# Longer edge-loop body, first feature chunks loaded ahead of the branch, reordered start of the node phase

A Trainium2 kernel in raw Bass, reviewed for correctness before it was run.

## The reference

~~~python
import numpy as np
import jax
import jax.numpy as jnp
def _softmax(x, axis=-1):
    return jax.nn.softmax(x, axis=axis)
def _gelu(x):
    return jax.nn.gelu(x, approximate=True)
def _silu(x):
    return jax.nn.silu(x)
def _sigmoid(x):
    return jax.nn.sigmoid(x)
def _layernorm(x, axis=-1, eps=1e-05):
    m = jnp.mean(x, axis=axis, keepdims=True)
    v = jnp.var(x, axis=axis, keepdims=True)
    return (x - m) / jnp.sqrt(v + eps)
def _scatter_add(tgt, idx, src, axis=0):
    return tgt.at[idx].add(src)
def _segment_sum(src, seg, n):
    return jax.ops.segment_sum(src, seg, n)
kernel_name = 'mk_gnn_resnorm_d1_gnn_r8_3ff2d0'
def setup_inputs(seed: int=0):
    np.random.seed(seed)
    _w = jnp.asarray
    def _rec_inputs():
        import jax
        import jax.numpy as jnp
        _gk = jax.random.key(seed)
        x = -0.0003713 + 1 * jax.random.normal(jax.random.fold_in(_gk, 1), (6250, 128), jnp.float32)
        _s = jax.random.randint(jax.random.fold_in(_gk, 2), (50000,), 0, 6250, jnp.int32)
        _d = jax.random.randint(jax.random.fold_in(_gk, 3), (50000,), 0, 6250, jnp.int32)
        _loop = jnp.arange(6250, dtype=jnp.int32)
        src = jnp.concatenate([_s, _d, _loop])
        dst = jnp.concatenate([_d, _s, _loop])
        _o = jnp.argsort(dst, stable=True)
        src = src[_o]
        dst = dst[_o]
        edge_attr_5 = 0.000254407 + 0.99978 * jax.random.normal(jax.random.fold_in(_gk, 11), (106250, 5), jnp.float32)
        return (x, src, dst, edge_attr_5)
    x, src, dst, edge_attr_5 = _rec_inputs()
    def _L0_gnn_setup():
        import jax, jax.numpy as jnp
        import numpy as np
        N_NODES = 12500
        N_EDGES = 200000
        D_IN = 128
        D_MSG = 128
        D_HID = 128
        D_EDGE = 5
        D_CAT = D_IN + D_MSG
        D_U1, D_U2, D_OUT = (214, 172, 128)
        def _leaky(x):
            return jax.nn.leaky_relu(x, negative_slope=0.01)
        key = jax.random.key(seed)
        ks = jax.random.split(key, 12)
        def kaiming(k, shape):
            fan_in = shape[1]
            gain = np.sqrt(2.0 / (1.0 + 0.01 ** 2))
            return jax.random.normal(k, shape, dtype=jnp.float32) * (gain / np.sqrt(fan_in))
        x = jax.random.normal(ks[0], (N_NODES, D_IN), dtype=jnp.float32)
        edge_index = jax.random.randint(ks[1], (2, N_EDGES), 0, N_NODES, dtype=jnp.int64)
        edge_attr = jax.random.normal(ks[2], (N_EDGES, D_EDGE), dtype=jnp.float32)
        return {'x': x, 'edge_index': edge_index, 'edge_attr': edge_attr, 'Wm1': kaiming(ks[3], (D_HID, D_EDGE)), 'bm1': jnp.zeros((D_HID,), jnp.float32), 'Wm2': kaiming(ks[4], (D_HID, D_HID)), 'bm2': jnp.zeros((D_HID,), jnp.float32), 'Wm3': kaiming(ks[5], (D_MSG, D_HID)), 'bm3': jnp.zeros((D_MSG,), jnp.float32), 'ln_g': jnp.ones((D_CAT,), jnp.float32), 'ln_b': jnp.zeros((D_CAT,), jnp.float32), 'Wu1': kaiming(ks[6], (D_U1, D_CAT)), 'bu1': jnp.zeros((D_U1,), jnp.float32), 'Wu2': kaiming(ks[7], (D_U2, D_U1)), 'bu2': jnp.zeros((D_U2,), jnp.float32), 'Wu3': kaiming(ks[8], (D_OUT, D_U2)), 'bu3': jnp.zeros((D_OUT,), jnp.float32)}
    _L0_gnn_all = _L0_gnn_setup()
    _L0_gnn_in = {k: v for k, v in _L0_gnn_all.items() if k in ('Wm1', 'bm1', 'Wm2', 'bm2', 'Wm3', 'bm3', 'ln_g', 'ln_b', 'Wu1', 'bu1', 'Wu2', 'bu2', 'Wu3', 'bu3')}
    del _L0_gnn_all
    return {'x': x, 'src': src, 'dst': dst, 'edge_attr_5': edge_attr_5, 'L0_gnn_Wm1': _L0_gnn_in['Wm1'], 'L0_gnn_bm1': _L0_gnn_in['bm1'], 'L0_gnn_Wm2': _L0_gnn_in['Wm2'], 'L0_gnn_bm2': _L0_gnn_in['bm2'], 'L0_gnn_Wm3': _L0_gnn_in['Wm3'], 'L0_gnn_bm3': _L0_gnn_in['bm3'], 'L0_gnn_ln_g': _L0_gnn_in['ln_g'], 'L0_gnn_ln_b': _L0_gnn_in['ln_b'], 'L0_gnn_Wu1': _L0_gnn_in['Wu1'], 'L0_gnn_bu1': _L0_gnn_in['bu1'], 'L0_gnn_Wu2': _L0_gnn_in['Wu2'], 'L0_gnn_bu2': _L0_gnn_in['bu2'], 'L0_gnn_Wu3': _L0_gnn_in['Wu3'], 'L0_gnn_bu3': _L0_gnn_in['bu3']}
def reference(x, src, dst, edge_attr_5, L0_gnn_Wm1, L0_gnn_bm1, L0_gnn_Wm2, L0_gnn_bm2, L0_gnn_Wm3, L0_gnn_bm3, L0_gnn_ln_g, L0_gnn_ln_b, L0_gnn_Wu1, L0_gnn_bu1, L0_gnn_Wu2, L0_gnn_bu2, L0_gnn_Wu3, L0_gnn_bu3):
    import jax
    import jax.numpy as jnp
    def _L0_gnn_ref(x, edge_index, edge_attr, Wm1, bm1, Wm2, bm2, Wm3, bm3, ln_g, ln_b, Wu1, bu1, Wu2, bu2, Wu3, bu3):
        import jax, jax.numpy as jnp
        import numpy as np
        N_NODES = 12500
        N_EDGES = 200000
        D_IN = 128
        D_MSG = 128
        D_HID = 128
        D_EDGE = 5
        D_CAT = D_IN + D_MSG
        D_U1, D_U2, D_OUT = (214, 172, 128)
        def _leaky(x):
            return jax.nn.leaky_relu(x, negative_slope=0.01)
        h = _leaky(edge_attr @ Wm1.T + bm1)
        h = _leaky(h @ Wm2.T + bm2)
        msg = h @ Wm3.T + bm3
        dst = edge_index[1]
        aggr = jax.ops.segment_sum(msg, dst, num_segments=x.shape[0])
        cat = jnp.concatenate([x, aggr], axis=-1)
        mu = jnp.mean(cat, axis=-1, keepdims=True)
        var = jnp.mean((cat - mu) ** 2, axis=-1, keepdims=True)
        nrm = (cat - mu) * jax.lax.rsqrt(var + 1e-05) * ln_g + ln_b
        u = _leaky(nrm @ Wu1.T + bu1)
        u = _leaky(u @ Wu2.T + bu2)
        return u @ Wu3.T + bu3
    edge_index = jnp.stack([src, dst])
    x = _layernorm(x + _L0_gnn_ref(x, edge_index, edge_attr_5, L0_gnn_Wm1, L0_gnn_bm1, L0_gnn_Wm2, L0_gnn_bm2, L0_gnn_Wm3, L0_gnn_bm3, L0_gnn_ln_g, L0_gnn_ln_b, L0_gnn_Wu1, L0_gnn_bu1, L0_gnn_Wu2, L0_gnn_bu2, L0_gnn_Wu3, L0_gnn_bu3), axis=-1)
    return x
_drawn_inputs = setup_inputs
def setup_inputs(seed=0):
    import zlib
    import numpy as np
    out = dict(_drawn_inputs(seed))
    spreads = {'L0_gnn_bm1': (0.0, 0.1),
     'L0_gnn_bm2': (0.0, 0.1),
     'L0_gnn_bm3': (0.0, 0.1),
     'L0_gnn_ln_g': (1.0, 0.2),
     'L0_gnn_ln_b': (0.0, 0.1),
     'L0_gnn_bu1': (0.0, 0.1),
     'L0_gnn_bu2': (0.0, 0.1),
     'L0_gnn_bu3': (0.0, 0.1)}
    factors = {}
    for name, (base, spread) in spreads.items():
        noise = np.random.default_rng([zlib.crc32(name.encode()), seed]).standard_normal(out[name].shape)
        drawn = base * np.exp(spread * noise) if base else spread * noise
        out[name] = jnp.asarray(drawn.astype(out[name].dtype))
    for name, factor in factors.items():
        out[name] = (out[name] * factor).astype(out[name].dtype)
    return out
~~~

## The kernel before

This version passed the check below.

Parts that the change does not touch are left out, as marked.

~~~python
import concourse.bass as bass
from concourse import mybir
from contextlib import ExitStack
import numpy as np
F32 = mybir.dt.float32
F32R = mybir.dt.float32r
BF16 = mybir.dt.bfloat16
I32 = mybir.dt.int32
ALU = mybir.AluOpType
ACT = mybir.ActivationFunctionType
AX = mybir.AxisListType
NODES, EDGES, D, DE = 6250, 106250, 128, 5
U1, U2 = 214, 172
P = 128
GT = 4
GE = GT * P
PIECE = 8192
PIECES = -(-EDGES // PIECE)
EPAD = PIECES * PIECE
GROUPS = EPAD // GE
TILES = EPAD // P
R = DE + 1
K54 = 9 * R
PC = R * PIECE // P
CHUNK = 2048
CG = CHUNK // GE
BODY = 2 * CG
TURNS = GROUPS // BODY
PG = PIECE // GE
W = D + 1
WH = D + 2
WL = WH + D
WIN = 64
NT = -(-NODES // P)
LASTROWS = NODES - (NT - 1) * P
ST = 4
SUPERS = -(-NT // ST)
H1, H2 = U1 // 2, U2 // 2
NB = 7
SLOPE = 0.01
EPS = 1e-5
def gnn_kernel(nc, ea, dst_t, dst_g, x, wm1, wm1t, bm1, wm2t, bm2, wm3t, bm3, ln_g, ln_b,
               wu1t, bu1, wu2t, bu2, wu3t, bu3, out):
    ctx = ExitStack()
    with ctx:
        def sb(name, shape, dt=F32):
            return ctx.enter_context(nc.sbuf_tensor(name, shape, dt))
        def sem(name):
            return ctx.enter_context(nc.semaphore(name))
        parts_dram = nc.dram_tensor("parts_dram", [PIECES, K54, PIECE], BF16)
        wparts_dram = nc.dram_tensor("wparts_dram", [3 * R, 2 * D], BF16)
        meta_dram = nc.dram_tensor("meta_dram", [3, GROUPS], I32)
        ps = ctx.enter_context(nc.psum_tensor("ps", [P, 8, 512], F32))
# ... lines 54 to 60 left out
        wpart = sb("wpart", [R, 3, 2, D], BF16)
        w54 = sb("w54", [K54, 2, D], BF16)
        w2t = sb("w2t", [D, D])
        w3t = sb("w3t", [D, D])
# ... lines 65 to 88 left out
        dst_rel = sb("dst_rel", [P, TILES])
        a54 = sb("a54", [K54, 2, CHUNK], BF16)
        shared = sb("shared", [P, 4, 2, GE])
        h1, relu2 = (shared[:, n, :, :] for n in range(2))
        h2 = shared[:, 2:4, :, :].rearrange("p a b e -> p (a b) e")
        h2_parts = sb("h2_parts", [P, 4, GT, WL], F32R)
        onehot = sb("onehot", [P, 2, GE], F32R)
        acc = sb("acc", [P, 2, NT, W])
        shift = sb("shift", [P, NT, W])
# ... lines 98 to 115 left out
        o_sb = sb("o_sb", [P, 2, ST, D])
        gdst = shift[0:GROUPS // 2, :, :].rearrange("p a b -> p (a b)")[:, 0:2 * GE].bitcast(I32)\
            .rearrange("p (a e) -> p a e", a=2)
        node_iota = shift[:, :, :].rearrange("p a b -> p (a b)")[:, 0:NT * P]
# ... lines 120 to 124 left out
        ea_in = sem("ea_in")
        dst_in = sem("dst_in")
        consts = sem("consts")
        pool_ident = sem("pool_ident")
# ... lines 129 to 132 left out
        parts_ready = sem("parts_ready")
        parts_out = sem("parts_out")
        wparts_out = sem("wparts_out")
        meta_step = sem("meta_step")
# ... lines 137 to 141 left out
        acc_zero = sem("acc_zero")
        chunk_in = [sem(f"chunk_in{n}") for n in range(2)]
        s1_done = sem("s1_done")
        h1_ready = sem("h1_ready")
        s2_done = sem("s2_done")
        relu2_ready = sem("relu2_ready")
        h2_ready = sem("h2_ready")
# ... lines 149 to 166 left out
        edges_done = sem("edges_done")
        shift_in = [sem(f"shift_in{n}") for n in range(2)]
        agg_ready = sem("agg_ready")
        a1_done = sem("a1_done")
# ... lines 171 to 188 left out
        y_ready = sem("y_ready")
        ybn_ready = sem("ybn_ready")
        yrstd_step = sem("yrstd_step")
        rstd_ready = sem("rstd_ready")
        yrstd_ready = sem("yrstd_ready")
        out_ready = sem("out_ready")
        out_stored = [sem(f"out_stored{n}") for n in range(2)]
        N_WEIGHTS, N_LATE = 5, 14
        def node_steps(eng, step, first, last):
            lo, hi = 3, 9
            for s in range(first, lo):
                step(s, s % 2, lambda q, s=s: 0 <= s + q < SUPERS, s)
            with eng.Fori(0, (hi - lo) // 2) as i:
                for j in range(2):
                    step(2 * i + lo + j, (lo + j) % 2, lambda q: True, None)
            for s in range(hi, last + 1):
                step(s, s % 2, lambda q, s=s: 0 <= s + q < SUPERS, s)
        def tiles_of(s, q, static):
            return ST if static is None or static + q < SUPERS - 1 else NT - ST * (SUPERS - 1)
        def from_tile(s, q):
            return (s + q) * ST
        block = ctx.enter_context(nc.Block())
        @block.sync
        def _(sp):
            sp.dma_start(ea_sb[:, :], ea[0]).then_inc(ea_in, 16)
            sp.dma_start(gdst[:, :, :], dst_g.rearrange("p (a e) -> p a e", a=2)).then_inc(dst_in, 16)
            sp.dma_start(dst_sb[:, :], dst_t).then_inc(dst_in, 16)
            def store_parts(q):
                sp.wait_ge(parts_ready, q + 1)
                for p in range(3):
                    rows = parts_dram[bass.ds(q, 1), 3 * R * p:3 * R * (p + 1), :]
                    sp.dma_start(rows.rearrange("q (rep r) n -> (q rep) (r n)", rep=3)
                                 .rearrange("rep (x c) -> x rep c", x=P),
                                 ea_part[:, p, :].unsqueeze(1).to_broadcast([P, 3, PC])).then_inc(parts_out, 16)
            def load_piece(q):
                sp.dma_start(ea_sb[:, :], ea[bass.ds(q, 1), :, :].rearrange("q p c -> (q p) c")).then_inc(ea_in, 16)
            sp.wait_ge(meta_step, 6)
            sp.dma_start(meta_dram.ap().rearrange("k (p a) -> p k a", a=2), gmeta[:, :, :]).then_inc(meta_out, 16)
            store_parts(0)
            load_piece(1)
            sp.wait_ge(meta_out, 16)
            sp.dma_start(base_b[:, :], meta_dram[0, :].partition_broadcast(P)).then_inc(meta_in, 16)
            sp.dma_start(meta_row[:, :], meta_dram[1:3, :].rearrange("(a k) g -> a (k g)", a=1)).then_inc(meta_in, 16)
            def load_late():
                for dst, src in [
                    (w3t[:, :], wm3t), (bm3b[:, :], bm3.partition_broadcast(P)),
                    (wu1[:, :, :], wu1t.rearrange("(a p) m -> p a m", p=P)),
                    (wu2[:, :, :], wu2t.rearrange("(a p) m -> p a m", p=H1)),
                    (wu3[:, :, :], wu3t.rearrange("(a p) m -> p a m", p=H2)),
                    (bu3b[:, :], bu3.partition_broadcast(P)),
                ]:
                    sp.dma_start(dst, src).then_inc(late_in, 16)
                for dst, src, rows in [(lng, ln_g, P), (lnb, ln_b, P), (bu1c, bu1, H1), (bu2c, bu2, H2)]:
                    sp.dma_start(dst[:, :], src.rearrange("(a p) -> p a", p=rows),
                                 allow_slow_non_contiguous=True).then_inc(late_in, 16)
            def load_x(n):
                a, b = n * (NT // 3), (n + 1) * (NT // 3)
                sp.dma_start(x_sb[:, a:b, :], x[a * P:b * P, :].rearrange("(t p) f -> p t f", p=P)).then_inc(late_in, 16)
                if n == 2:
                    sp.wait_ge(x_zero, 1)
                    sp.dma_start(x_sb[0:LASTROWS, NT - 1, :], x[(NT - 1) * P:NODES, :]).then_inc(late_in, 16)
            sp.wait_ge(flag_ready, 1)
            general = sp.value_load(flag[0:1, 0:1], min_val=0, max_val=1)
            with sp.If(general < 1):
                def load_chunk(q, k, free):
                    if free:
                        sp.wait_ge(s2_done, q * PG + CG * (k - 1))
                    sp.dma_start(a54[:, k % 2, :], parts_dram[bass.ds(q, 1), :, k * CHUNK:(k + 1) * CHUNK]
                                 .rearrange("q r n -> (q r) n")).then_inc(chunk_in[k % 2], 16)
                def feed(q, first, store, load):
                    sp.wait_ge(parts_out, 48 * (q + 1))
                    load_chunk(q, 0, not first)
                    load_chunk(q, 1, not first)
                    load_chunk(q, 2, True)
                    load_chunk(q, 3, True)
                    if store:
                        store_parts(q + 1)
                    if load:
                        load_piece(q + 2)
                feed(0, True, True, True)
                load_late()
                feed(1, False, True, True)
                load_x(0)
                with sp.Fori(2, PIECES - 2) as q:
                    feed(q, False, True, True)
                feed(PIECES - 2, False, True, False)
                load_x(1)
                feed(PIECES - 1, False, False, False)
                load_x(2)
            with sp.Else():
                load_late()
                for n in range(3):
                    load_x(n)
                with sp.Fori(1, PIECES - 1) as q:
                    store_parts(q)
                    load_piece(q + 1)
                store_parts(PIECES - 1)
                sp.wait_ge(parts_out, 48 * PIECES)
                with sp.Fori(0, PIECES) as q:
                    with sp.Fori(0, PIECE // P) as k:
                        sp.wait_ge(g_s2_done, q * (PIECE // P) + k + 1)
                        sp.dma_start(a54[:, 0, 0:P], parts_dram[bass.ds(q, 1), :, bass.ds(k * P, P)]
                                     .rearrange("q r n -> (q r) n")).then_inc(g_tile_in, 16)
            sp.wait_ge(edges_done, 1)
            for n, (a, b) in enumerate([(0, 2 * ST), (2 * ST, NT)]):
                lo = max(a, 1)
                sp.dma_start(shift[0:WIN, lo:b, :], acc[WIN:P, 1, lo - 1:b - 1, :]).then_inc(shift_in[n], 16)
                sp.dma_start(shift[WIN:P, a:b, :], acc[0:WIN, 1, a:b, :]).then_inc(shift_in[n], 16)
            for s in range(SUPERS):
                t0 = s * ST * P
                sp.wait_ge(out_ready, s + 1)
                if s < SUPERS - 1:
                    sp.dma_start(out[t0:t0 + ST * P, :].rearrange("(t p) f -> p t f", p=P), o_sb[:, s % 2, :, :])\
                        .then_inc(out_stored[s % 2], 16)
                else:
                    sp.dma_start(out[t0:NODES, :], o_sb[0:LASTROWS, s % 2, 0, :]).then_inc(out_stored[s % 2], 16)
            sp.wait_ge(out_stored[0], 16 * ((SUPERS + 1) // 2))
            sp.wait_ge(out_stored[1], 16 * (SUPERS // 2))
        @block.scalar
        def _(act):
            act.dma_start(w1n[:, 0:DE], wm1).then_inc(weights_in, 16)
            act.dma_start(w1n[:, DE:R], bm1.rearrange("(p a) -> p a", a=1)).then_inc(weights_in, 16)
            act.dma_start(w1t[0:DE, :], wm1t).then_inc(weights_in, 16)
# ... lines 312 to 318 left out
            act.wait_ge(wparts_out, 16)
            act.dma_start(w54[:, :, :].rearrange("k h n -> k (h n)"),
                          wparts_dram.ap().partition_broadcast(3)).then_inc(w54_in, 16)
            act.wait_ge(flag_ready, 1)
            general = act.value_load(flag[0:1, 0:1], min_val=0, max_val=1)
            with act.If(general < 1):
# ... lines 325 to 327 left out
                def second_relu(g, j):
                    act.wait_ge(s2_done, g + 1)
                    act.activation(relu2[:, j % 2, :], ps[:, 2 + j % 2, :], ACT.Relu, scale=1.0 - SLOPE)\
                        .then_inc(relu2_ready, 1)
                def high_part(g, j):
                    act.wait_ge(h2_ready, g + 1)
                    act.activation(h2_parts[:, j % 4, :, 0:D], h2[:, j % 4, :].rearrange("p (t f) -> p t f", t=GT),
                                   ACT.Copy).then_inc(hi_ready, 1)
                def act_edge_step(s, j, peeled, last=False):
                    if not peeled:
                        for value in (s - 1, s - 2, s + 1):
                            act.compute_val(value)
                    if not (peeled and s < 2) and not (last and s - 2 >= GROUPS):
                        second_relu(s - 2, (j - 2) % BODY)
                    if not (peeled and s < 3):
                        high_part(s - 3, (j - 3) % BODY)
                    if not last:
                        first_relu(s, j)
                for j in range(BODY):
                    act_edge_step(j, j, True)
                with act.Fori(1, TURNS) as i:
                    for j in range(BODY):
                        act_edge_step(i * BODY + j, j, False)
                for j in range(3):
                    act_edge_step(GROUPS + j, j, True, True)
            with act.Else():
                with act.Fori(0, TILES) as t:
# ... lines 355 to 361 left out
            def copy_aggT(s, q, static):
                nt = tiles_of(s, q, static)
                act.wait_ge(a1_done, s + q + 1)
                if static is None or static + q >= 1:
                    act.wait_ge(a2_done, s + q)
                act.activation(aggT[:, 0:nt * P], ps[:, 0, 0:nt * P], ACT.Copy).then_inc(aggT_ready, 1)
            def scale_nrmT(s, static):
                n = tiles_of(s, 0, static) * P
                if static is None or static >= 1:
                    act.wait_ge(u1_done, 2 * s)
                for h in range(2):
# ... lines 373 to 375 left out
            def add_bias(s, static, done, read, z, bank, bias, rows, ready):
                n = tiles_of(s, 0, static) * P
                for h in range(2):
                    act.wait_ge(done, 2 * s + h + 1)
                    if static is None or static >= 1:
                        act.wait_ge(read, 2 * s + h - 1)
                    act.activation(z[:, h, 0:n], ps[0:rows, bank + h, 0:n], ACT.Identity, bias=bias[:, h:h + 1])\
# ... lines 383 to 396 left out
            def finish(s, q, par, static):
# ... lines 398 to 407 left out
                last.then_inc(out_ready, 1)
            def act_step(s, par, has, static):
                if has(0):
                    scale_nrmT(s, static)
# ... lines 412 to 425 left out
        def _(pool):
            pool.memset(b2row[:, :], 0.0).then_inc(b2row_zero, 1)
            pool.iota(iota[:, :], pattern=[[1, P]], base=0, channel_multiplier=0,
                      allow_small_or_imprecise_dtypes=True).then_inc(consts, 1)
            pool.memset(zero_pc[:, :], 0.0).then_inc(split_step, 1)
            def split_quarter(q, n, first):
                pool.wait_ge(split_step, 3 * q + n + 1)
                if n == 0:
                    pool.wait_ge(ea_in, 16 * (q + 1))
                    if not first:
                        pool.wait_ge(parts_out, 48 * q)
                    pool.tensor_tensor(ea_part[:, 0, :], ea_sb[:, :], zero_pc[:, :], ALU.add).then_inc(split_step, 1)
                elif n == 1:
# ... lines 439 to 441 left out
                else:
                    pool.tensor_tensor(ea_part[:, 2, :], ea_sb[:, :], ea_part[:, 1, :], ALU.subtract).then_inc(parts_ready, 1)
            def split_piece(q, first):
                for n in range(4):
                    split_quarter(q, n, first)
# ... lines 447 to 474 left out
            with pool.Else():
                pool.iota(node_iota, pattern=[[1, NT * P]], base=0, channel_multiplier=0,
                          allow_small_or_imprecise_dtypes=True).then_inc(g_iota, 1)
                with pool.Fori(1, PIECES) as q:
                    split_piece(q, False)
# ... lines 480 to 491 left out
            def scales(n, nt, b, ready, step, used, used_per, used_from, mv_, r, m, done):
# ... lines 493 to 495 left out
                pool.tensor_tensor(r[:, b, 0:nt], mv_[:, 0:nt, 1], eps[:, 0:nt], ALU.add).then_inc(step, 1)
                pool.tensor_scalar(m[:, b, 0:nt], mv_[:, 0:nt, 0], -1.0, None, ALU.mult).then_inc(step, 1)
                pool.wait_ge(step, 3 * n + 2)
                pool.tensor_tensor(r[:, b, 0:nt], r[:, b, 0:nt], half[:, 0:nt], ALU.pow).then_inc(step, 1)
                pool.wait_ge(step, 3 * n + 3)
                pool.tensor_tensor(m[:, b, 0:nt], m[:, b, 0:nt], r[:, b, 0:nt], ALU.mult).then_inc(done, 1)
            def pool_step(s, par, has, static):
                if has(-1):
                    scales(s - 1, tiles_of(s, -1, static), 1 - par, ystats_ready, yrstd_step, out_ready, 1,
# ... lines 505 to 512 left out
        def _(dve):
            dve.wait_ge(dst_in, 32)
            dve.tensor_reduce(gmin[:, :], gdst[:, :, :], AX.X, ALU.min).then_inc(meta_step, 1)
            dve.tensor_reduce(gmax[:, :], gdst[:, :, :], AX.X, ALU.max).then_inc(meta_step, 1)
            dve.wait_ge(meta_step, 2)
            dve.tensor_scalar(gmeta[:, 0, :], gmin[:, :], -WIN, None, ALU.bitwise_and).then_inc(meta_step, 1)
            dve.tensor_scalar(gpar[:, :], gmin[:, :], 6, 1, ALU.logical_shift_right, ALU.bitwise_and)
            dve.tensor_scalar(ghalf[:, :], gmin[:, :], 7, None, ALU.logical_shift_right).then_inc(meta_step, 1)
            dve.wait_ge(meta_step, 4)
            dve.tensor_tensor(gmeta[:, 2, :], gmax[:, :], gmeta[:, 0, :], ALU.subtract).then_inc(meta_step, 1)
# ... lines 523 to 539 left out
            dve.wait_ge(meta_step, 7)
            dve.tensor_scalar(flag[:, :], span_max[:, :], float(P), None, ALU.is_ge).then_inc(flag_ready, 1)
            dve.tensor_tensor(dst_rel[:, :].rearrange("p (g t) -> p g t", t=GT),
                              dst_sb[:, :].rearrange("p (g t) -> p g t", t=GT),
# ... lines 544 to 554 left out
            with dve.If(general < 1):
# ... lines 556 to 558 left out
                def make_onehot(g, j):
                    dve.tensor_tensor(onehot[:, j % 2, :].rearrange("p (t n) -> p t n", n=P),
                                      iota[:, :].unsqueeze(1).to_broadcast([P, GT, P]),
                                      dst_rel[:, bass.ds(g * GT, GT)].unsqueeze(2).to_broadcast([P, GT, P]),
                                      ALU.is_equal).then_inc(onehot_ready, 1)
                def window(g):
                    slot = dve.value_load(meta_row[0:1, bass.ds(g, 1)], min_val=0, max_val=2 * NT - 1)
                    return acc[:, :, :, :].rearrange("p a b c -> p (a b) c")[:, bass.ds(slot, 1), :]\
                        .rearrange("p a c -> p (a c)")
                def add_high(g, j, peeled, dst):
                    if not (peeled and g < 1):
                        dve.wait_ge(acc_done, g)
                    dve.tensor_tensor(dst, ps[:, 4 + j % 4, 0:W], dst, ALU.add).then_inc(acc_hi_done, 1)
# ... lines 572 to 575 left out
                LAG = 5
                def dve_edge_step(s, j, peeled, last=False):
                    if not peeled:
                        for value in (s - LAG, s - LAG + 1, s):
                            dve.compute_val(value)
                    adds = not (peeled and s < LAG)
                    if adds:
                        dst = window(s - LAG)
                        dve.wait_ge(s3_done, s - LAG + 1)
                    if not (peeled and s < 3) and not (last and s - 3 >= GROUPS):
                        make_onehot(s - 3, (j - 3) % BODY)
                    if adds:
                        add_high(s - LAG, (j - LAG) % BODY, peeled, dst)
                    if not (peeled and s < 1) and not (last and s - 1 >= GROUPS):
                        second_leaky(s - 1, (j - 1) % BODY)
                    if adds:
                        add_low(s - LAG, (j - LAG) % BODY, dst)
                for j in range(BODY):
                    dve_edge_step(j, j, True)
                with dve.Fori(1, TURNS) as i:
                    for j in range(BODY):
                        dve_edge_step(i * BODY + j, j, False)
                for j in range(LAG):
                    dve_edge_step(GROUPS + j, j, True, True)
                dve.wait_ge(acc_done, GROUPS)
            with dve.Else():
                dve.wait_ge(g_iota, 1)
                with dve.Fori(0, TILES) as t:
                    dve.wait_ge(g_relu2_ready, t + 1)
                    leaky_sum(h2[:, 0, 0:P], ps[:, 1, 0:P], relu2[:, 0, 0:P]).then_inc(g_h2_ready, 1)
                    for w in range(NB):
                        n = t * NB + w
                        dve.tensor_scalar(onehot[:, :, :].rearrange("p a b -> p (a b)")[:, 0:NB * P],
                                          node_iota[:, w * NB * P:(w + 1) * NB * P],
                                          dst_sb[:, bass.ds(t, 1)], None, ALU.is_equal).then_inc(g_onehot, 1)
                        dve.wait_ge(g_s3_done, n + 1)
                        for bank, (a, b) in enumerate([(0, 3), (3, 6), (6, NB)]):
                            dst = acc[:, 0, w * NB + a:w * NB + b, :]
                            last = dve.tensor_tensor(
                                dst, ps[:, 2 + bank, 0:(b - a) * WH].rearrange("p (a c) -> p a c", c=WH)[:, :, 0:W],
                                dst, ALU.add)
                        last.then_inc(g_acc_done, 1)
                        dve.wait_ge(g_acc_done, n + 1)
            dve.memset(shift[0:WIN, 0, :], 0.0).then_inc(edges_done, 1)
            dve.wait_ge(late_in, 16 * N_LATE)
            dve.wait_ge(shift_in[0], 32)
            dve.wait_ge(edges_done, 1)
            def gather(s, q, par, static):
                nt = tiles_of(s, q, static)
                t0 = from_tile(s, q)
                b = 1 - par
                if static is not None and static + q == 2:
                    dve.wait_ge(shift_in[1], 32)
                if static is None or static + q >= 2:
                    dve.wait_ge(a1_done, s + q - 1)
                dve.tensor_tensor(agg[:, b, 0:nt, :], acc[:, 0, bass.ds(t0, nt), :], shift[:, bass.ds(t0, nt), :],
                                  ALU.add).then_inc(agg_ready, 1)
            def x_stats(s, q, static):
                nt = tiles_of(s, q, static)
                t0 = from_tile(s, q)
                if static is None or static + q >= 1:
                    dve.wait_ge(stats_ready, s + q)
                for t in range(nt):
                    dve.bn_stats(bn[:, t, 0:6], x_sb[:, bass.ds(t0 + t, 1), :].rearrange("p a f -> p (a f)"))
            def messages(s, q, par, static):
                nt = tiles_of(s, q, static)
                b = par
                dve.wait_ge(a2_done, s + q + 1)
                dve.wait_ge(agg_ready, s + q + 1)
                if static is None or static + q >= 2:
                    dve.wait_ge(nrm_ready, 2 * (s + q - 1))
                if static is None or static + q >= 1:
                    dve.wait_ge(rstd_ready, s + q)
                for t in range(nt):
                    last = dve.scalar_tensor_tensor(out=msg[:, b, t, :], in0=bm3b[:, :], scalar=agg[:, b, t, D:W],
                                                    in1=ps[:, 0, t * P:(t + 1) * P], op0=ALU.mult, op1=ALU.add)
                last.then_inc(msg_ready, 1)
# ... lines 653 to 661 left out
            def mlp_leaky(s, static, z_ready, read, read_per, u, z, ready):
                n = tiles_of(s, 0, static) * P
                for h in range(2):
                    if h == 0 and (static is None or static >= 1):
                        dve.wait_ge(read, read_per * s)
                    dve.wait_ge(z_ready, 2 * s + h + 1)
                    leaky(u[:, h, 0:n], z[:, h, 0:n]).then_inc(ready, 1)
            def residual(s, q, par, static):
                nt = tiles_of(s, q, static)
                b = 1 - par
                dve.wait_ge(u3_done, s + q + 1)
                dve.wait_ge(xb_ready, s + q + 1)
                if static is None or static + q >= 2:
                    dve.wait_ge(out_ready, s + q - 1)
                dve.tensor_tensor(y[:, b, 0:nt, :], ps[:, 7, 0:nt * P].rearrange("p (t f) -> p t f", f=D),
                                  xb[:, b, 0:nt, :], ALU.add).then_inc(y_ready, 1)
                if static is None or static + q >= 1:
                    dve.wait_ge(yrstd_ready, s + q)
                dve.wait_ge(y_ready, s + q + 1)
                for t in range(nt):
                    last = dve.bn_stats(ybn[:, t, :], y[:, b, t, :])
                last.then_inc(ybn_ready, 1)
            def y_moments(s, q, par, static):
                nt = tiles_of(s, q, static)
                for t in range(nt):
                    last = dve.bn_aggr(ymv[:, t, :], ybn[:, t, :])
                last.then_inc(ystats_ready, 1)
            def dve_step(s, par, has, static):
                if has(-1):
                    residual(s, -1, par, static)
                    dve.wait_ge(ybn_ready, s)
                if has(2):
                    x_stats(s, 2, static)
                if has(-1):
                    y_moments(s, -1, par, static)
                if has(0):
                    mlp_leaky(s, static, z1_ready, u2_done, 2, u1, z1, u1_ready)
                if has(2):
                    messages(s, 2, par, static)
                    dve.wait_ge(bn_ready, s + 3)
                if has(3):
                    gather(s, 3, par, static)
                if has(2):
                    moments(s, 2, par, static)
                if has(0):
                    mlp_leaky(s, static, z2_ready, u3_done, 1, u2, z2, u2_ready)
            node_steps(dve, dve_step, -3, SUPERS)
        @block.tensor
        def _(pe):
            pe.wait_ge(weights_in, 16 * N_WEIGHTS)
            pe.matmul(ps[0:R, 7, 0:D], w1n[:, :], w2t[:, :], start=True, stop=True).then_inc(lin_mm, 1)
            pe.wait_ge(w54_in, 16)
            pe.wait_ge(flag_ready, 1)
            general = pe.value_load(flag[0:1, 0:1], min_val=0, max_val=1)
            with pe.If(general < 1):
                def layer1(g, j, turn):
                    if j % CG == 0:
                        pe.wait_ge(chunk_in[j // CG], 16 * (turn + 1))
                    e0 = (j % CG) * GE
                    pe.matmul(ps[:, j % 2, :], w54[:, 0, :], a54[:, j // CG, e0:e0 + GE],
                              start=True, stop=True).then_inc(s1_done, 1)
                def layer2(g, j, peeled):
                    if not (peeled and g < 2):
                        pe.wait_ge(h2_ready, g - 1)
                    pe.wait_ge(h1_ready, g + 1)
                    for t in range(GT):
                        pe.matmul(ps[:, 2 + j % 2, t * P:(t + 1) * P], h1[:, j % 2, t * P:(t + 1) * P],
                                  w2t[:, :], start=t == 0, stop=False, skip_group_check=True)
                    for t in range(GT):
                        e0 = (j % CG) * GE + t * P
                        last = pe.matmul(ps[:, 2 + j % 2, t * P:(t + 1) * P], a54[:, j // CG, e0:e0 + P],
                                         w54[:, 1, :], start=False, stop=True, skip_group_check=True)
                    last.then_inc(s2_done, 1)
                def edge_sum(g, j):
                    pe.wait_ge(lo_ready, g + 1)
                    pe.wait_ge(onehot_ready, g + 1)
                    for t in range(GT):
                        last = pe.matmul(ps[:, 4 + j % 4, 0:WL], onehot[:, j % 2, t * P:(t + 1) * P],
                                         h2_parts[:, j % 4, t, :], start=t == 0, stop=t == GT - 1)
                    last.then_inc(s3_done, 1)
                LAG = 5
                def pe_edge_step(s, j, turn, peeled, last=False):
                    if not peeled:
                        for value in (s - 1, s - 3, s - 4):
                            pe.compute_val(value)
                    if not (peeled and s < 2) and not (last and s - 2 >= GROUPS):
                        layer2(s - 2, (j - 2) % BODY, peeled)
                    if not last:
                        layer1(s, j, turn)
                    if not (peeled and s < LAG):
                        edge_sum(s - LAG, (j - LAG) % BODY)
                pe.wait_ge(ones_ready, 2)
                for j in range(BODY):
                    pe_edge_step(j, j, 0, True)
                with pe.Fori(1, TURNS) as i:
                    for j in range(BODY):
                        pe_edge_step(i * BODY + j, j, i, False)
                for j in range(LAG):
                    pe_edge_step(GROUPS + j, j, None, True, True)
            with pe.Else():
                pe.wait_ge(ones_ready, 2)
                pe.sem_inc(g_s2_done, 1)
                with pe.Fori(0, TILES) as t:
                    pe.wait_ge(g_tile_in, 16 * (t + 1))
                    pe.matmul(ps[:, 0, 0:P], w54[:, 0, :], a54[:, 0, 0:P], start=True, stop=True).then_inc(g_s1_done, 1)
                    pe.wait_ge(g_h1_ready, t + 1)
                    pe.matmul(ps[:, 1, 0:P], a54[:, 0, 0:P], w54[:, 1, :], start=True, stop=False)
                    pe.matmul(ps[:, 1, 0:P], h1[:, 0, 0:P], w2t[:, :], start=False, stop=True).then_inc(g_s2_done, 1)
                    pe.wait_ge(g_lo_ready, t + 1)
                    for w in range(NB):
                        pe.wait_ge(g_onehot, t * NB + w + 1)
                        for k in range(NB):
                            c0 = (k % 3) * WH
                            hot = onehot[:, k * P // GE, k * P % GE:k * P % GE + P]
                            pe.matmul(ps[:, 2 + k // 3, c0:c0 + WH], hot, h2_parts[:, 0, 0, 0:WH], start=True, stop=False)
                            last = pe.matmul(ps[:, 2 + k // 3, c0:c0 + D], hot, h2_parts[:, 0, 0, WH:WL],
                                             start=False, stop=True)
                        last.then_inc(g_s3_done, 1)
            pe.wait_ge(pool_ident, 2)
            pe.wait_ge(late_in, 16 * N_LATE)
            def transpose_agg(s, q, par, static):
                nt = tiles_of(s, q, static)
                pe.wait_ge(agg_ready, s + q + 1)
                if static is None or static + q >= 1:
                    pe.wait_ge(msg_ready, s + q)
                for t in range(nt):
                    last = pe.transpose(ps[:, 0, t * P:(t + 1) * P], agg[:, par, t, 0:D], ident[:, :])
                last.then_inc(a1_done, 1)
            def product_msg(s, q, static):
                nt = tiles_of(s, q, static)
                pe.wait_ge(aggT_ready, s + q + 1)
                for t in range(nt):
                    last = pe.matmul(ps[:, 0, t * P:(t + 1) * P], aggT[:, t * P:(t + 1) * P], w3t[:, :],
                                     start=True, stop=True)
                last.then_inc(a2_done, 1)
            def transpose_nrm(s, par, static):
                nt = tiles_of(s, 0, static)
                pe.wait_ge(nrm_ready, 2 * (s + 1))
                if static is None or static >= 1:
                    pe.wait_ge(nrmT_ready, 2 * s)
                for h in range(2):
# ... lines 803 to 805 left out
            def mlp_layer(s, static, in_ready, read, bank, w, act_in, rows, done):
                n = tiles_of(s, 0, static) * P
                if static is None or static >= 1:
                    pe.wait_ge(read, 2 * s)
                for k in range(2):
# ... lines 811 to 816 left out
            def last_layer(s, q, static):
                nt = tiles_of(s, q, static)
                if static is None or static + q >= 1:
                    pe.wait_ge(y_ready, s + q)
                for k in range(2):
                    pe.wait_ge(u2_ready, 2 * (s + q) + k + 1)
                    for t in range(nt):
                        last = pe.matmul(ps[:, 7, t * P:(t + 1) * P], u2[:, k, t * P:(t + 1) * P], wu3[:, k, :],
                                         start=k == 0 and t == 0, stop=k == 1, skip_group_check=True)
                last.then_inc(u3_done, 1)
            def pe_step(s, par, has, static):
                if has(0):
                    transpose_nrm(s, par, static)
# ... lines 830 to 840 left out
def kernel(x, src, dst, edge_attr_5, L0_gnn_Wm1, L0_gnn_bm1, L0_gnn_Wm2, L0_gnn_bm2, L0_gnn_Wm3, L0_gnn_bm3,
# ... lines 842 to 866 left out
    args = [nc.dram_tensor(f"in_{k}", a.shape, mybir.dt.from_np(a.dtype), kind="ExternalInput").ap()
            for k, a in arrays.items()]
    out = nc.dram_tensor("out", (NODES, D), F32, kind="ExternalOutput").ap()
# ... lines 870 to 873 left out
~~~

## The change

The edge loop is unrolled over a whole piece of 16 groups instead of 8, so that the engines cross half as many loop edges. The group-index load is issued first, and the first two feature chunks are fetched before the sync queue learns which path the kernel takes, so the tensor engine finds them ready. In the node phase the vector engine does the first supertile's statistics of `x` while the shifted windows are still arriving. It also gathers the second supertile before the first supertile's messages.

~~~diff
--- before.py
+++ after.py
@@ -23,11 +23,11 @@
 K54 = 9 * R
 PC = R * PIECE // P
 CHUNK = 2048
 CG = CHUNK // GE
-BODY = 2 * CG
+PG = PIECE // GE
+BODY = PG
 TURNS = GROUPS // BODY
-PG = PIECE // GE
 W = D + 1
 WH = D + 2
 WL = WH + D
 WIN = 64
@@ -209,10 +209,10 @@
             return (s + q) * ST
         block = ctx.enter_context(nc.Block())
         @block.sync
         def _(sp):
+            sp.dma_start(gdst[:, :, :], dst_g.rearrange("p (a e) -> p a e", a=2)).then_inc(dst_in, 16)
             sp.dma_start(ea_sb[:, :], ea[0]).then_inc(ea_in, 16)
-            sp.dma_start(gdst[:, :, :], dst_g.rearrange("p (a e) -> p a e", a=2)).then_inc(dst_in, 16)
             sp.dma_start(dst_sb[:, :], dst_t).then_inc(dst_in, 16)
             def store_parts(q):
                 sp.wait_ge(parts_ready, q + 1)
                 for p in range(3):
@@ -246,20 +246,24 @@
                 sp.dma_start(x_sb[:, a:b, :], x[a * P:b * P, :].rearrange("(t p) f -> p t f", p=P)).then_inc(late_in, 16)
                 if n == 2:
                     sp.wait_ge(x_zero, 1)
                     sp.dma_start(x_sb[0:LASTROWS, NT - 1, :], x[(NT - 1) * P:NODES, :]).then_inc(late_in, 16)
+            def load_chunk(q, k, free):
+                if free:
+                    sp.wait_ge(s2_done, q * PG + CG * (k - 1))
+                sp.dma_start(a54[:, k % 2, :], parts_dram[bass.ds(q, 1), :, k * CHUNK:(k + 1) * CHUNK]
+                             .rearrange("q r n -> (q r) n")).then_inc(chunk_in[k % 2], 16)
+            sp.wait_ge(parts_out, 48)
+            load_chunk(0, 0, False)
+            load_chunk(0, 1, False)
             sp.wait_ge(flag_ready, 1)
             general = sp.value_load(flag[0:1, 0:1], min_val=0, max_val=1)
             with sp.If(general < 1):
-                def load_chunk(q, k, free):
-                    if free:
-                        sp.wait_ge(s2_done, q * PG + CG * (k - 1))
-                    sp.dma_start(a54[:, k % 2, :], parts_dram[bass.ds(q, 1), :, k * CHUNK:(k + 1) * CHUNK]
-                                 .rearrange("q r n -> (q r) n")).then_inc(chunk_in[k % 2], 16)
                 def feed(q, first, store, load):
-                    sp.wait_ge(parts_out, 48 * (q + 1))
-                    load_chunk(q, 0, not first)
-                    load_chunk(q, 1, not first)
+                    if not first:
+                        sp.wait_ge(parts_out, 48 * (q + 1))
+                        load_chunk(q, 0, True)
+                        load_chunk(q, 1, True)
                     load_chunk(q, 2, True)
                     load_chunk(q, 3, True)
                     if store:
                         store_parts(q + 1)
@@ -283,8 +287,9 @@
                     store_parts(q)
                     load_piece(q + 1)
                 store_parts(PIECES - 1)
                 sp.wait_ge(parts_out, 48 * PIECES)
+                sp.wait_ge(chunk_in[0], 16)
                 with sp.Fori(0, PIECES) as q:
                     with sp.Fori(0, PIECE // P) as k:
                         sp.wait_ge(g_s2_done, q * (PIECE // P) + k + 1)
                         sp.dma_start(a54[:, 0, 0:P], parts_dram[bass.ds(q, 1), :, bass.ds(k * P, P)]
@@ -617,16 +622,15 @@
                         last.then_inc(g_acc_done, 1)
                         dve.wait_ge(g_acc_done, n + 1)
             dve.memset(shift[0:WIN, 0, :], 0.0).then_inc(edges_done, 1)
             dve.wait_ge(late_in, 16 * N_LATE)
-            dve.wait_ge(shift_in[0], 32)
             dve.wait_ge(edges_done, 1)
             def gather(s, q, par, static):
                 nt = tiles_of(s, q, static)
                 t0 = from_tile(s, q)
                 b = 1 - par
-                if static is not None and static + q == 2:
-                    dve.wait_ge(shift_in[1], 32)
+                if static is not None and static + q in (0, 2):
+                    dve.wait_ge(shift_in[(static + q) // 2], 32)
                 if static is None or static + q >= 2:
                     dve.wait_ge(a1_done, s + q - 1)
                 dve.tensor_tensor(agg[:, b, 0:nt, :], acc[:, 0, bass.ds(t0, nt), :], shift[:, bass.ds(t0, nt), :],
                                   ALU.add).then_inc(agg_ready, 1)
@@ -689,18 +693,22 @@
             def dve_step(s, par, has, static):
                 if has(-1):
                     residual(s, -1, par, static)
                     dve.wait_ge(ybn_ready, s)
-                if has(2):
+                if has(2) and static != -2:
                     x_stats(s, 2, static)
                 if has(-1):
                     y_moments(s, -1, par, static)
                 if has(0):
                     mlp_leaky(s, static, z1_ready, u2_done, 2, u1, z1, u1_ready)
+                if static == -3:
+                    x_stats(0, 0, 0)
+                if static == -2:
+                    gather(s, 3, par, static)
                 if has(2):
                     messages(s, 2, par, static)
                     dve.wait_ge(bn_ready, s + 3)
-                if has(3):
+                if has(3) and static != -2:
                     gather(s, 3, par, static)
                 if has(2):
                     moments(s, 2, par, static)
                 if has(0):
@@ -715,11 +723,12 @@
             general = pe.value_load(flag[0:1, 0:1], min_val=0, max_val=1)
             with pe.If(general < 1):
                 def layer1(g, j, turn):
                     if j % CG == 0:
-                        pe.wait_ge(chunk_in[j // CG], 16 * (turn + 1))
+                        n = j // CG
+                        pe.wait_ge(chunk_in[n % 2], turn * (8 * BODY // CG) + 16 * (n // 2 + 1))
                     e0 = (j % CG) * GE
-                    pe.matmul(ps[:, j % 2, :], w54[:, 0, :], a54[:, j // CG, e0:e0 + GE],
+                    pe.matmul(ps[:, j % 2, :], w54[:, 0, :], a54[:, j // CG % 2, e0:e0 + GE],
                               start=True, stop=True).then_inc(s1_done, 1)
                 def layer2(g, j, peeled):
                     if not (peeled and g < 2):
                         pe.wait_ge(h2_ready, g - 1)
@@ -728,9 +737,9 @@
                         pe.matmul(ps[:, 2 + j % 2, t * P:(t + 1) * P], h1[:, j % 2, t * P:(t + 1) * P],
                                   w2t[:, :], start=t == 0, stop=False, skip_group_check=True)
                     for t in range(GT):
                         e0 = (j % CG) * GE + t * P
-                        last = pe.matmul(ps[:, 2 + j % 2, t * P:(t + 1) * P], a54[:, j // CG, e0:e0 + P],
+                        last = pe.matmul(ps[:, 2 + j % 2, t * P:(t + 1) * P], a54[:, j // CG % 2, e0:e0 + P],
                                          w54[:, 1, :], start=False, stop=True, skip_group_check=True)
                     last.then_inc(s2_done, 1)
                 def edge_sum(g, j):
                     pe.wait_ge(lo_ready, g + 1)
~~~

## The check

The check is the build for the chip, then a run in the instruction-level simulator with its race detector on. The run must end, and the outputs must be finite and agree with the reference within bounds. The ways it can end:

A. it passes
B. a data race: two accesses to the same memory (SBUF, PSUM or DRAM) that nothing orders, a PSUM bank conflict among them
C. a semaphore race: a wait that different increments can meet, or an increment or clear that is not ordered with a wait and can change what the wait sees
D. deadlock or hang: instructions wait on each other for ever, whether the build finds the cycle, the simulator stops, or the run times out
E. NaN or inf turns up in an output or on the way
F. wrong values: finite, but they differ from the reference by more than the check allows
G. a read of memory that was never written or still holds another tile's data, or an access out of bounds
H. the build refuses the kernel: no space, an operand or instruction that the hardware rules do not allow, or a check of the builder such as low-precision accumulation
I. the chip stops the program with an error

## The review, before the run

**Constants.** `GROUPS` is 208. `BODY` goes from 8 to 16 and `TURNS` from 26 to 13, so 13 × 16 = 208 with no remainder. `PG` is now defined before `BODY` uses it. The visible `j % 2` and `j % 4` slots keep their values, also where `(j - LAG) % BODY` is passed for `j`, because 16 is a multiple of 4 and 208 of 16. The epilogue steps at `GROUPS + j` still reach the right slots.

**`chunk_in` counts.** Each piece has four chunks, two per semaphore, so each semaphore gains 32 per turn. The wait is `turn * (8 * BODY // CG) + 16 * (n // 2 + 1)`, with 8·16/4 = 32. Turn 0 waits for 16, 16, 32, 32 and turn 1 for 48, 48, 64, 64. The last wait is 416, which is 26 loads of 16. Two loads on one semaphore are never in flight together: chunk c waits until layer 2 has consumed chunk c−2, and the PE had to see that chunk's full count first.

**`a54` reuse.** Both PE reads now use `j // CG % 2`, the half that `a54[:, k % 2, :]` fills. Chunk (q, k) waits for `s2_done >= 16q + 4(k-1)`, the end of the groups of the chunk two earlier. Layer 1 of those groups precedes their layer 2 on the PE. For progress, chunk 2 needs `s2_done` 4, reached in step 5, and layer 1 wants it in step 8. Chunk 3 needs 8, reached in step 9, and is wanted in step 12.

**Loads before the branch.** `sp.wait_ge(parts_out, 48)` covers all three stores of piece 0 before `parts_dram` is read. `feed(0, True, ...)` skips chunks 0 and 1, so they are loaded once. Of the sync queue's DMAs the flag needs only those already issued above this point, so the new wait closes no cycle. In the general branch `sp.wait_ge(chunk_in[0], 16)` orders the early load before `a54[:, 0, 0:P]` is overwritten. Half 1 is not used there.

**DMA order at the start.** `ea_in` and `dst_in` are separate, and `dve.wait_ge(dst_in, 32)` needs both index loads. Swapping the issue order changes nothing.

**`shift`.** Gather 0 now waits for `shift_in[0]` at 32 and gather 2 for `shift_in[1]`. Gather 1 reads tiles 4–7, inside the first transfer pair (tiles 0–7), after gather 0's wait. Nothing between the old wait and gather 0 reads `shift`. The memset of its first row is still waited for through `edges_done`.

**`bn`.** `x_stats(0, 0, 0)` runs in step −3, after the `late_in` wait of 14 × 16 that covers all of `x_sb`. Step −2 skips its copy, so supertile 0 is done exactly once. Moments 0 still follow `bn_ready` 1, which a later instruction of the same in-order engine raises. `x_stats` for supertile 1 still waits for `stats_ready` 1.

**`agg`.** In step −2 gather 1 runs before messages 0. `par` is 1 in step −3 and 0 in step −2, so gather 0 writes slot 0 and gather 1 slot 1. Messages 0 and the first transposes read slot 0. `agg_ready` may stand at 2 while a reader waits for 1, but both increments come in order from the vector engine, so the first one always satisfies that wait. Gather 2 reuses slot 0 after `a1_done` 1 and after messages 0. The second gather is skipped by `static != -2`, so the total of increments is unchanged. Inside `Fori`, `static` is None and both special cases stay off.

**PSUM, numerics, space.** The moved work touches no PSUM. Sums keep their order and no buffer grows.

**Least trust.** The pool edge loop is not shown. If it hard-codes two bodies per piece, the larger `BODY` would break its splitting or its `lo_ready` count. Its splitting is per piece, and `PG` already existed, which suggests it does not. Register use is the other unseen point: `compute_val` and `value_load` calls per body double, though each value lives only a few steps.

Chances: A 89%, B 3%, C 1%, D 3%, E 0.5%, F 1%, G 0.5%, H 1.5%, I 0.5%.

Forecast: A

## The result

The version passed the check.

## Which parts matter

Each of these was run through the same check:

- the change without its part at lines 27 to 214 (from `BODY = 2 * CG`) of the kernel before: passed the check
- the change without its part at lines 250 to 261 (from `sp.wait_ge(flag_ready, 1)`) of the kernel before: passed the check
- the change without its part at lines 287 to 621 (from `with sp.Fori(0, PIECES) as q:`) of the kernel before: passed the check

## Why

**The longer body keeps its counts.** `GROUPS` is 208, so `BODY` 16 gives 13 turns with no remainder. On the fast path each piece sends four chunks, two to each `chunk_in` semaphore, so each gains 32 per turn. The wait `turn * (8 * BODY // CG) + 16 * (n // 2 + 1)` asks for 16, 16, 32, 32 in turn 0 and for 48, 48, 64, 64 in turn 1.

Leaving out the part from `BODY = 2 * CG` puts `BODY` back to 8 under the new formula. The step per turn is then 16 and `n` is 0 or 1, which gives the old `16 * (turn + 1)`. That run passed too, so the formula holds for both sizes.

Had the wait stayed at `16 * (turn + 1)`, chunk 2 of turn 0 would have been admitted on chunk 0's 16, while its own load could still be in flight. Without `% 2` in `a54[:, j // CG % 2, ...]` the index would reach 3 in a dimension of 2. Both slips: not run.

**The two halves of `a54`.** On the fast path the load of every chunk after the first two waits on `sp.wait_ge(s2_done, q * PG + CG * (k - 1))`, the end of layer 2 of the chunk two earlier. The PE reached that layer 2 only after seeing that chunk's full count, so two loads on one `chunk_in` are never in flight together.

**The early loads.** `sp.wait_ge(parts_out, 48)` covers the three stores of piece 0. `feed` skips chunks 0 and 1 when `first` is true, so they are counted once. Loading them twice would have put every later wait one load ahead of its data (not run). With the early loads left out the version still passed, because chunks 0 and 1 are then issued inside the branch with the same counts.

**The general branch.** That same run also tells which branch ran. With the early loads removed, the added `sp.wait_ge(chunk_in[0], 16)` would have no increment on the general path, since `load_chunk` is the only printed code that raises `chunk_in` and there it sits inside `If`. The run ended, so it evidently took the fast path. The inputs agree: 512 sorted edges cover about 30 of 6250 nodes, and the base lies at most 63 below the first, so the span should stay under `P`.

The run without the part from `with sp.Fori(0, PIECES) as q:` drops that added wait and also passed. This does not show the wait to be needless. By the code, it orders the early write of `a54[:, 0, :]` before the first tile's load into `a54[:, 0, 0:P]`.

**The node phase.** That last run also kept the old `dve.wait_ge(shift_in[0], 32)` ahead of the gathers. Passing with and without it fits the new wait inside `gather`: supertile 0 waits for `shift_in[0]`, whose transfers fill tiles 0 to 7 apart from the memset rows of tile 0, and supertile 2 waits for `shift_in[1]`.

Statistics 0 run once, in step −3, after the `late_in` wait (10 loads from `load_late`, 4 from `load_x`). Gather 1 runs once, in step −2, into the other `agg` slot from gather 0. Without the `static != -2` guard on the second gather call, gather 1 would have run twice and `agg_ready` would have run one ahead (not run).

**Not settled.** No run isolates the node-phase reordering, and the general branch was evidently never entered. The pool's edge loop and `moments` are left out above; the pass covers them only on the fast path.

## On a chip

The Trainium skill, "DMA: Bandwidth & Descriptors", says that sharing a queue does not make a DMA see what an earlier one wrote and that only the full completion count means the data has landed; by the code, each `a54` reload on the fast path rests on such counts. A chip run would still have to show that the timing gain exists, and inputs with a wide node span would have to exercise the general branch; nothing above shows either.

## The review in hindsight

The forecast was right. The step that decided it was the `chunk_in` count, "Turn 0 waits for 16, 16, 32, 32 and turn 1 for 48, 48, 64, 64", together with the `s2_done` bound on each reload of `a54`.

The pool loop, named as the place of least trust, held with `BODY` at 16 and, in the run without the part from `BODY = 2 * CG`, at 8.

One thing is missing. The review rightly says what `sp.wait_ge(chunk_in[0], 16)` orders in the general branch. It does not ask whether the drawn inputs can raise the flag. Sorted destinations with about 30 nodes to a group make that very unlikely, so the ordering there rests on reading only. The forecast does not change.

## What to carry to other kernels

When a loop body grows to take several buffer turns, recompute the semaphore step per trip and the slot index together; a wait formula written in terms of the body size can be tested at the old size, as one run here did. When a load moves ahead of a branch, count its increment on both paths and order it before the first reuse of its buffer on each. Ask which path the check's inputs take: a wait that can be removed without failing a run may simply sit on a path that never ran.
